# A change to a kernel

A Trainium2 kernel in Tile for eight cores. Each change is traced through the code before it is run; then its result is given, and at the end why.

## The reference

~~~python
import numpy as np
import jax
import jax.numpy as jnp
def _softmax(x, axis=-1):
    return jax.nn.softmax(x, axis=axis)
def _gelu(x):
    return jax.nn.gelu(x, approximate=True)
def _silu(x):
    return jax.nn.silu(x)
def _sigmoid(x):
    return jax.nn.sigmoid(x)
def _layernorm(x, axis=-1, eps=1e-05):
    m = jnp.mean(x, axis=axis, keepdims=True)
    v = jnp.var(x, axis=axis, keepdims=True)
    return (x - m) / jnp.sqrt(v + eps)
def _scatter_add(tgt, idx, src, axis=0):
    return tgt.at[idx].add(src)
def _segment_sum(src, seg, n):
    return jax.ops.segment_sum(src, seg, n)
kernel_name = 'mk_adj_ffn_d1_adj_r2_facdbe'
def setup_float32(seed: int=0):
    np.random.seed(seed)
    _w = jnp.asarray
    def _rec_inputs():
        import jax
        import jax.numpy as jnp
        _gk = jax.random.key(0)
        x = -8.776e-05 + 1 * jax.random.normal(jax.random.fold_in(_gk, 1), (10000, 128), jnp.float32)
        _a = jax.random.bernoulli(jax.random.fold_in(_gk, 2), 0.0004, (10000, 10000))
        _a = jnp.logical_or(_a, jnp.eye(10000, dtype=bool))
        _af = _a.astype(jnp.float32)
        _af = _af * jax.random.uniform(jax.random.fold_in(_gk, 3), (10000, 10000), jnp.float32, 0.05, 1)
        adj = _af
        return (x, adj)
    x, adj = _rec_inputs()
    def _L0_gnn_setup():
        import jax, jax.numpy as jnp
        import numpy as np
        N_USER = 10000
        N_ITEM = 10000
        HID = 128
        key = jax.random.key(0)
        k1, k2, k3, k4, k5, k6, k7 = jax.random.split(key, 7)
        scale = 1.0 / np.sqrt(HID)
        return {'user_feat': jax.random.normal(k1, (N_USER, HID), dtype=jnp.float32), 'item_feat': jax.random.normal(k2, (N_ITEM, HID), dtype=jnp.float32), 'adj': jax.random.uniform(k3, (N_USER, N_ITEM), dtype=jnp.float32), 'W_item': jax.random.uniform(k4, (HID, HID), dtype=jnp.float32, minval=-scale, maxval=scale), 'b_item': jax.random.uniform(k5, (HID,), dtype=jnp.float32, minval=-scale, maxval=scale), 'W_user': jax.random.uniform(k6, (HID, HID), dtype=jnp.float32, minval=-scale, maxval=scale), 'b_user': jax.random.uniform(k7, (HID,), dtype=jnp.float32, minval=-scale, maxval=scale)}
    _L0_gnn_all = _L0_gnn_setup()
    _L0_gnn_in = {k: v for k, v in _L0_gnn_all.items() if k in ('item_feat', 'W_item', 'b_item', 'W_user', 'b_user')}
    del _L0_gnn_all
    def _L0_ffn_setup():
        import jax, jax.numpy as jnp
        import numpy as np
        TOP_K = 2
        LN_EPS = 1e-05
        key = jax.random.key(0)
        ks = jax.random.split(key, 8)
        B, S, D, E, H = (16, 512, 128, 8, 512)
        x = jax.random.normal(ks[0], (B, S, D), dtype=jnp.float32)
        Wr = jax.random.normal(ks[1], (D, E), dtype=jnp.float32) * 0.1
        br = jnp.zeros((E,), dtype=jnp.float32)
        ln_g = jnp.ones((E, D), dtype=jnp.float32)
        ln_b = jnp.zeros((E, D), dtype=jnp.float32)
        W1 = jax.random.normal(ks[2], (E, D, H), dtype=jnp.float32) * (1.0 / np.sqrt(D))
        b1 = jnp.zeros((E, H), dtype=jnp.float32)
        W2 = jax.random.normal(ks[3], (E, H, D), dtype=jnp.float32) * (1.0 / np.sqrt(H))
        b2 = jnp.zeros((E, D), dtype=jnp.float32)
        return {'x': x, 'Wr': Wr, 'br': br, 'ln_g': ln_g, 'ln_b': ln_b, 'W1': W1, 'b1': b1, 'W2': W2, 'b2': b2}
    _L0_ffn_all = _L0_ffn_setup()
    _L0_ffn_in = {k: v for k, v in _L0_ffn_all.items() if k in ('Wr', 'br', 'ln_g', 'ln_b', 'W1', 'b1', 'W2', 'b2')}
    del _L0_ffn_all
    return {'x': x, 'adj': adj, 'L0_gnn_item_feat': _L0_gnn_in['item_feat'], 'L0_gnn_W_item': _L0_gnn_in['W_item'], 'L0_gnn_b_item': _L0_gnn_in['b_item'], 'L0_gnn_W_user': _L0_gnn_in['W_user'], 'L0_gnn_b_user': _L0_gnn_in['b_user'], 'L0_ffn_Wr': _L0_ffn_in['Wr'], 'L0_ffn_br': _L0_ffn_in['br'], 'L0_ffn_ln_g': _L0_ffn_in['ln_g'], 'L0_ffn_ln_b': _L0_ffn_in['ln_b'], 'L0_ffn_W1': _L0_ffn_in['W1'], 'L0_ffn_b1': _L0_ffn_in['b1'], 'L0_ffn_W2': _L0_ffn_in['W2'], 'L0_ffn_b2': _L0_ffn_in['b2']}
def reference_float32(x, adj, L0_gnn_item_feat, L0_gnn_W_item, L0_gnn_b_item, L0_gnn_W_user, L0_gnn_b_user, L0_ffn_Wr, L0_ffn_br, L0_ffn_ln_g, L0_ffn_ln_b, L0_ffn_W1, L0_ffn_b1, L0_ffn_W2, L0_ffn_b2):
    import jax
    import jax.numpy as jnp
    def _L0_gnn_ref(user_feat, item_feat, adj, W_item, b_item, W_user, b_user):
        import jax, jax.numpy as jnp
        import numpy as np
        N_USER = 10000
        N_ITEM = 10000
        HID = 128
        h = item_feat @ W_item.T + b_item
        b = user_feat @ W_user.T + b_user
        return jax.nn.relu(adj @ h + b)
    def _L0_ffn_ref(x, Wr, br, ln_g, ln_b, W1, b1, W2, b2):
        import jax, jax.numpy as jnp
        import numpy as np
        TOP_K = 2
        LN_EPS = 1e-05
        B, S, D = x.shape
        N = B * S
        xt = x.reshape(N, D)
        logits = xt @ Wr + br
        probs = jax.nn.softmax(logits, axis=-1)
        top_p, top_idx = jax.lax.top_k(probs, TOP_K)
        weights = top_p / top_p.sum(axis=-1, keepdims=True)
        mu = xt.mean(axis=-1, keepdims=True)
        var = ((xt - mu) ** 2).mean(axis=-1, keepdims=True)
        xn = (xt - mu) * jax.lax.rsqrt(var + LN_EPS)
        xe = xn[None, :, :] * ln_g[:, None, :] + ln_b[:, None, :]
        h = jax.nn.gelu(jnp.einsum('end,edh->enh', xe, W1) + b1[:, None, :], approximate=False)
        y = jnp.einsum('enh,ehd->end', h, W2) + b2[:, None, :]
        y_tok = jnp.transpose(y, (1, 0, 2))
        sel = jnp.take_along_axis(y_tok, top_idx[:, :, None], axis=1)
        out = (weights[:, :, None] * sel).sum(axis=1)
        return out.reshape(B, S, D)
    x = x + _L0_gnn_ref(_layernorm(x, axis=-1), L0_gnn_item_feat, adj, L0_gnn_W_item, L0_gnn_b_item, L0_gnn_W_user, L0_gnn_b_user)
    x = x + _L0_ffn_ref(_layernorm(x, axis=-1)[None], L0_ffn_Wr, L0_ffn_br, L0_ffn_ln_g, L0_ffn_ln_b, L0_ffn_W1, L0_ffn_b1, L0_ffn_W2, L0_ffn_b2)[0]
    return x
_drawn_inputs = setup_float32
def setup_float32(seed=0):
    import zlib
    import numpy as np
    out = dict(_drawn_inputs(seed))
    spreads = {'L0_ffn_br': (0.0, 0.1),
     'L0_ffn_ln_g': (1.0, 0.2),
     'L0_ffn_ln_b': (0.0, 0.1),
     'L0_ffn_b1': (0.0, 0.1),
     'L0_ffn_b2': (0.0, 0.1)}
    factors = {}
    for name, (base, spread) in spreads.items():
        noise = np.random.default_rng([zlib.crc32(name.encode()), seed]).standard_normal(out[name].shape)
        drawn = base * np.exp(spread * noise) if base else spread * noise
        out[name] = jnp.asarray(drawn.astype(out[name].dtype))
    for name, factor in factors.items():
        out[name] = (out[name] * factor).astype(out[name].dtype)
    return out
def setup_inputs():
    return {k: jnp.asarray(v).astype(jnp.bfloat16) for k, v in setup_float32(0).items()}
def reference(**inputs):
    out = reference_float32(**{k: v.astype(jnp.float32) for k, v in inputs.items()})
    return jax.tree.map(lambda v: v.astype(jnp.bfloat16), out)
~~~

## The kernel

This version passes the check below.

~~~python
import concourse.bass as bass
from concourse import mybir
from concourse.masks import make_identity
BF = mybir.dt.bfloat16
F32 = mybir.dt.float32
U32 = mybir.dt.uint32
ACTF = mybir.ActivationFunctionType
OP = mybir.AluOpType
ALL = ("core_a", "core_b", "hbm")
NR = 1250
P = 125
NCH = 10
NB = 39
GW = NB * 64
REM = 4 * GW
D = 128
E = 8
H = 512
EPS = 1e-5
def input_shard_spec():
    return {"x": (ALL, None), "adj": (ALL, None)}
def kernel(tc, ins, outs):
    nc = tc.nc
    x, adj, item = ins["x"], ins["adj"], ins["L0_gnn_item_feat"]
    w_item, b_item = ins["L0_gnn_W_item"], ins["L0_gnn_b_item"]
    w_user, b_user = ins["L0_gnn_W_user"], ins["L0_gnn_b_user"]
    wr, br = ins["L0_ffn_Wr"], ins["L0_ffn_br"]
    ln_g, ln_b = ins["L0_ffn_ln_g"], ins["L0_ffn_ln_b"]
    w1, b1, w2, b2 = ins["L0_ffn_W1"], ins["L0_ffn_b1"], ins["L0_ffn_W2"], ins["L0_ffn_b2"]
    out = outs[0]
    adj_v = adj[:, :].rearrange("(p c) j -> p c j", c=NCH)
    with (
        tc.sbuf_pool(name="const", bufs=1) as cp,
        tc.sbuf_pool(name="atp", bufs=2) as atp,
        tc.sbuf_pool(name="work", bufs=2) as wp,
        tc.sbuf_pool(name="small", bufs=3) as sp,
        tc.psum_pool(name="zp", bufs=2) as zp,
        tc.psum_pool(name="hp", bufs=3) as hp,
        tc.psum_pool(name="yp", bufs=2) as yp,
        tc.psum_pool(name="mp", bufs=1) as mp,
    ):
        raws = [cp.tile([128, 4, GW], BF, name=f"raw{i}") for i in range(3)]
        for i in range(3):
            (nc.vector if i == 0 else nc.gpsimd).memset(raws[i][:, 3, :], 0.0)
        ident = cp.tile([128, 128], BF, name="ident")
        make_identity(nc, ident[:])
        xs = cp.tile([P, NCH, D], BF, name="xs")
        nc.scalar.dma_start(out=xs[:], in_=x[:, :].rearrange("(p c) d -> p c d", c=NCH))
        wi_n = cp.tile([128, 128], BF, name="wi_n")
        nc.scalar.dma_start(out=wi_n[:], in_=w_item[:, :])
        wu_n = cp.tile([128, 128], BF, name="wu_n")
        nc.scalar.dma_start(out=wu_n[:], in_=w_user[:, :])
        bi_bc = cp.tile([128, D], BF, name="bi_bc")
        nc.scalar.dma_start(out=bi_bc[:], in_=b_item[:].partition_broadcast(128))
        bu = cp.tile([1, D], BF, name="bu")
        nc.scalar.dma_start(out=bu[:], in_=b_user[:].partition_broadcast(1))
        br_bc = cp.tile([128, E], BF, name="br_bc")
        nc.scalar.dma_start(out=br_bc[:], in_=br[:].partition_broadcast(128))
        wr_s = cp.tile([128, E], BF, name="wr_s")
        nc.scalar.dma_start(out=wr_s[:], in_=wr[:, :])
        b2_s = cp.tile([E, D], BF, name="b2_s")
        nc.scalar.dma_start(out=b2_s[:], in_=b2[:, :])
        lng_n = cp.tile([E, D], BF, name="lng_n")
        nc.scalar.dma_start(out=lng_n[:], in_=ln_g[:, :])
        lnb_n = cp.tile([E, D], BF, name="lnb_n")
        nc.scalar.dma_start(out=lnb_n[:], in_=ln_b[:, :])
        b1_t = cp.tile([128, E, 4], BF, name="b1_t")
        nc.scalar.dma_start(out=b1_t[:], in_=b1[:, :].rearrange("e (p c) -> p e c", c=4))
        arem = cp.tile([P, NCH, 16], BF, name="arem")
        nc.scalar.dma_start(out=arem[:], in_=adj_v[:, :, REM : REM + 16])
        itr = cp.tile([16, 130], BF, name="itr")
        nc.gpsimd.memset(itr[:, 0:1], 1.0)
        nc.gpsimd.memset(itr[:, 129:130], 0.0)
        nc.scalar.dma_start(out=itr[:, 1:129], in_=item[REM : REM + 16, :])
        itm = cp.tile([128, NB, 258], BF, name="itm")
        nc.gpsimd.memset(itm[:, :, 0:1], 1.0)
        nc.gpsimd.memset(itm[:, :, 257:258], 1.0)
        for g in range(4):
            nc.sync.dma_start(
                out=itm[32 * g : 32 * g + 32, :, 1:257],
                in_=item[g * GW : (g + 1) * GW, :].rearrange("(b r q) d -> r b (q d)", r=32, q=2),
            )
        def load(c):
            r = raws[c % 3]
            for g in range(4):
                src = adj_v[:, c, g * GW : (g + 1) * GW]
                nc.sync.dma_start(
                    out=r[32 * g : 32 * g + 32, 0:3, :], in_=src[0:96].rearrange("(t u) j -> u t j", u=32)
                )
                nc.sync.dma_start(out=r[32 * g : 32 * g + 29, 3, :], in_=src[96:125])
        ats = [None] * NCH
        def transp(c):
            r = raws[c % 3]
            at = atp.tile([128, NB, 128, 2], BF, name="at")
            ats[c] = at
            v = at[:].bitcast(F32).rearrange("p b u o -> p b (u o)")
            for t in range(4):
                nc.vector.transpose(v[:, :, 32 * t : 32 * t + 32], r[:, t, :].bitcast(F32))
        load(0)
        load(1)
        w1_s = cp.tile([128, E, H], BF, name="w1_s")
        nc.sync.dma_start(out=w1_s[:], in_=w1[:, :, :].rearrange("e d h -> d e h"))
        w2_s = cp.tile([128, E, 4, D], BF, name="w2_s")
        nc.sync.dma_start(out=w2_s[:], in_=w2[:, :, :].rearrange("e (p c) d -> p e c d", c=4))
        iota8 = cp.tile([128, E], F32, name="iota8")
        nc.gpsimd.iota(iota8[:], [[1, E]], base=0, channel_multiplier=0, allow_small_or_imprecise_dtypes=True)
        halfs = cp.tile([128, 2], F32, name="halfs")
        nc.gpsimd.memset(halfs[:, 0:1], -0.5)
        nc.gpsimd.memset(halfs[:, 1:2], 0.5)
        mhalf = cp.tile([128, NCH], F32, name="mhalf")
        nc.gpsimd.memset(mhalf[:], -0.5)
        ones1 = cp.tile([1, 128], BF, name="ones1")
        nc.gpsimd.memset(ones1[:], 1.0)
        def pe_t(dst, src, k, m, eng=None):
            ps = mp.tile([128, 128], BF, name="m")
            nc.tensor.transpose(ps[:k, :m], src, ident[:m, :m])
            if eng is None:
                nc.scalar.copy(dst, ps[:k, :m])
            else:
                eng.tensor_copy(dst, ps[:k, :m])
        wiT = cp.tile([128, 128], BF, name="wiT")
        pe_t(wiT[:], wi_n[:], 128, 128)
        wuT = cp.tile([128, 128], BF, name="wuT")
        pe_t(wuT[:], wu_n[:], 128, 128)
        lngT = cp.tile([128, E], F32, name="lngT")
        pe_t(lngT[:], lng_n[:], 128, E)
        lnbT = cp.tile([128, E], BF, name="lnbT")
        pe_t(lnbT[:], lnb_n[:], 128, E)
        aremT = cp.tile([16, NCH, 128], BF, name="aremT")
        for c in range(NCH):
            pe_t(aremT[:, c, :P], arem[:, c, :], 16, P)
        st0 = cp.tile([P, NCH, 6], F32, name="st0")
        mv0 = cp.tile([P, NCH, 2], F32, name="mv0")
        for c in range(NCH):
            nc.vector.bn_stats(st0[:, c, :], xs[:, c, :])
        for c in range(NCH):
            nc.vector.bn_aggr(mv0[:, c, :], st0[:, c, :])
        ve0 = cp.tile([P, NCH], F32, name="ve0")
        nc.gpsimd.tensor_scalar(out=ve0[:], in0=mv0[:, :, 1], scalar1=EPS, scalar2=None, op0=OP.add)
        r0 = cp.tile([P, NCH], F32, name="r0")
        nc.gpsimd.tensor_tensor(out=r0[:], in0=ve0[:], in1=mhalf[:P, :], op=OP.pow)
        xn0T = cp.tile([128, NCH, 128], BF, name="xn0T")
        for c in range(NCH):
            xn0 = sp.tile([P, D], BF, name="xn0")
            nc.vector.tensor_scalar(
                out=xn0[:], in0=xs[:, c, :], scalar1=mv0[:, c, 0:1], scalar2=r0[:, c : c + 1],
                op0=OP.subtract, op1=OP.mult,
            )
            pe_t(xn0T[:, c, :P], xn0[:], 128, P)
        w1p = cp.tile([128, E, 4, 128], BF, name="w1p")
        b1p = cp.tile([128, E * 4], F32, name="b1p")
        def prep_ffn():
            pb = mp.tile([128, E * 4], F32, name="m")
            for e in range(E):
                wv = w1_s[:, e, :].rearrange("d (p c) -> d c p", c=4)
                for k in range(4):
                    nc.tensor.matmul(pb[:, 4 * e + k : 4 * e + k + 1], wv[:, k, :], lnbT[:, e : e + 1], start=True, stop=True)
                nc.gpsimd.tensor_scalar(
                    out=w1p[:, e, :, :], in0=wv, scalar1=lngT[:, e : e + 1], scalar2=None, op0=OP.mult
                )
            nc.vector.tensor_tensor(out=b1p[:], in0=pb[:], in1=b1_t[:].rearrange("p e c -> p (e c)"), op=OP.add)
        zs = [None] * NCH
        def agg(c):
            z = zp.tile([P, 130], F32, name="z")
            zs[c] = z
            at = ats[c]
            nc.tensor.matmul(z[:, :], aremT[:, c, :P], itr[:], start=True, stop=False)
            for b in range(NB):
                nc.tensor.matmul(z[:, 0:129], at[:, b, 0:P, 0], itm[:, b, 0:129], start=False, stop=False)
                nc.tensor.matmul(z[:, 1:130], at[:, b, 0:P, 1], itm[:, b, 129:258], start=False, stop=(b == NB - 1))
        outb = cp.tile([128, NCH, D], BF, name="outb")
        xnTs, ws, x1s = [None] * NCH, [None] * NCH, [None] * NCH
        def post(c, xnT):
            z = zs[c]
            rs = sp.tile([P, 1], F32, name="rs")
            nc.vector.tensor_scalar(out=rs[:], in0=z[:, 0:1], scalar1=z[:, 129:130], scalar2=None, op0=OP.add)
            zb = sp.tile([P, D], BF, name="zb")
            nc.scalar.copy(zb[:], z[:, 1:129])
            zT = sp.tile([128, P], BF, name="zT")
            pe_t(zT[:], zb[:], 128, P)
            pre = mp.tile([P, D], F32, name="m")
            nc.tensor.matmul(pre[:], xn0T[:, c, :P], wuT[:], start=True, stop=False)
            nc.tensor.matmul(pre[:], ones1[:, :P], bu[:], start=False, stop=False)
            nc.tensor.matmul(pre[:], zT[:], wiT[:], start=False, stop=True)
            t = sp.tile([P, D], F32, name="t")
            nc.vector.scalar_tensor_tensor(out=t[:], in0=bi_bc[:P, :], scalar=rs[:], in1=pre[:], op0=OP.mult, op1=OP.add)
            x1 = sp.tile([P, D], F32, name="x1", bufs=5)
            nc.vector.scalar_tensor_tensor(out=x1[:], in0=t[:], scalar=0.0, in1=xs[:, c, :], op0=OP.max, op1=OP.add)
            st = sp.tile([P, 6], F32, name="st")
            nc.vector.bn_stats(st[:], x1[:])
            mv = sp.tile([P, 2], F32, name="mv")
            nc.vector.bn_aggr(mv[:], st[:])
            ve = sp.tile([P, 1], F32, name="ve")
            nc.gpsimd.tensor_scalar(out=ve[:], in0=mv[:, 1:2], scalar1=EPS, scalar2=None, op0=OP.add)
            r1 = sp.tile([P, 1], F32, name="r1")
            nc.gpsimd.tensor_tensor(out=r1[:], in0=ve[:], in1=halfs[:P, 0:1], op=OP.pow)
            se = sp.tile([P, 1], F32, name="se")
            nc.gpsimd.tensor_scalar(out=se[:], in0=mv[:, 1:2], scalar1=r1[:], scalar2=r1[:], op0=OP.mult, op1=OP.mult)
            nc.gpsimd.tensor_scalar(out=se[:], in0=se[:], scalar1=EPS, scalar2=None, op0=OP.add)
            r2 = sp.tile([P, 2], F32, name="r2")
            nc.gpsimd.tensor_tensor(out=r2[:], in0=se[:].broadcast_to([P, 2]), in1=halfs[:P, :], op=OP.pow)
            r12 = sp.tile([P, 1], F32, name="r12")
            nc.gpsimd.tensor_tensor(out=r12[:], in0=r1[:], in1=r2[:, 0:1], op=OP.mult)
            xn = sp.tile([P, D], BF, name="xn")
            nc.vector.tensor_scalar(
                out=xn[:], in0=x1[:], scalar1=mv[:, 0:1], scalar2=r12[:], op0=OP.subtract, op1=OP.mult
            )
            pe_t(xnT, xn[:], 128, P)
            lg = mp.tile([P, E], F32, name="m")
            nc.tensor.matmul(lg[:], xnT, wr_s[:], start=True, stop=True)
            l = sp.tile([P, E], F32, name="l")
            nc.vector.scalar_tensor_tensor(out=l[:], in0=lg[:], scalar=r2[:, 1:2], in1=br_bc[:P, :], op0=OP.mult, op1=OP.add)
            m8 = sp.tile([P, E], F32, name="m8")
            i8 = sp.tile([P, E], U32, name="i8")
            nc.vector.max(m8[:], l[:])
            nc.vector.max_index(i8[:], m8[:], l[:])
            idf = sp.tile([P, 2], F32, name="idf")
            nc.gpsimd.tensor_copy(idf[:], i8[:, 0:2])
            dd = sp.tile([P, 1], F32, name="dd")
            nc.gpsimd.tensor_tensor(out=dd[:], in0=m8[:, 0:1], in1=m8[:, 1:2], op=OP.subtract)
            th = sp.tile([P, 1], F32, name="th")
            nc.scalar.activation(th[:], dd[:], ACTF.Tanh, scale=0.5)
            wa = sp.tile([P, 2], F32, name="wa")
            nc.gpsimd.tensor_scalar(out=wa[:, 0:1], in0=th[:], scalar1=0.5, scalar2=0.5, op0=OP.mult, op1=OP.add)
            nc.gpsimd.tensor_scalar(out=wa[:, 1:2], in0=th[:], scalar1=-0.5, scalar2=0.5, op0=OP.mult, op1=OP.add)
            o1 = sp.tile([P, E], F32, name="o1")
            nc.gpsimd.tensor_scalar(out=o1[:], in0=iota8[:P, :], scalar1=idf[:, 0:1], scalar2=wa[:, 0:1], op0=OP.is_equal, op1=OP.mult)
            o2 = sp.tile([P, E], F32, name="o2")
            nc.gpsimd.tensor_scalar(out=o2[:], in0=iota8[:P, :], scalar1=idf[:, 1:2], scalar2=wa[:, 1:2], op0=OP.is_equal, op1=OP.mult)
            w = sp.tile([P, E], F32, name="w", bufs=5)
            nc.gpsimd.tensor_tensor(out=w[:], in0=o1[:], in1=o2[:], op=OP.add)
            wb = sp.tile([P, E], BF, name="wb")
            nc.gpsimd.tensor_copy(wb[:], w[:])
            wT = sp.tile([E, P], BF, name="wT")
            pe_t(wT[:], wb[:], E, P)
            pb2 = mp.tile([P, D], F32, name="m")
            nc.tensor.matmul(pb2[:], wT[:], b2_s[:], start=True, stop=True)
            acc = sp.tile([P, D], F32, name="acc", bufs=5)
            nc.vector.tensor_tensor(out=acc[:], in0=pb2[:], in1=x1[:], op=OP.add)
            ws[c], x1s[c] = w, acc
        def ffn(cs, xnT):
            n = len(cs)
            for e in range(E):
                hT = wp.tile([128, 4, n, P], BF, name="hT")
                for k2 in range(2):
                    h = hp.tile([128, 2, 256], F32, name="h")
                    for kk in range(2):
                        k = 2 * k2 + kk
                        hv = h[:, kk, 0 : n * P]
                        nc.tensor.matmul(hv, w1p[:, e, k, :], xnT[:].rearrange("p n u -> p (n u)"), start=True, stop=True)
                        nc.scalar.activation(
                            hT[:, k, :, :].rearrange("p n u -> p (n u)"), hv, ACTF.Gelu,
                            bias=b1p[:, 4 * e + k : 4 * e + k + 1],
                        )
                y = yp.tile([P, n, D], F32, name="y")
                for i, c in enumerate(cs):
                    for k in range(4):
                        nc.tensor.matmul(y[:, i, :], hT[:, k, i, :], w2_s[:, e, k, :], start=(k == 0), stop=(k == 3))
                for i, c in enumerate(cs):
                    dst = outb[:P, c, :] if e == E - 1 else x1s[c][:]
                    nc.vector.scalar_tensor_tensor(
                        out=dst, in0=y[:, i, :], scalar=ws[c][:, e : e + 1], in1=x1s[c][:], op0=OP.mult, op1=OP.add
                    )
        transp(0)
        prep_ffn()
        for c in range(NCH):
            if c + 2 < NCH:
                load(c + 2)
            if c + 1 < NCH:
                transp(c + 1)
            agg(c)
            if c % 2 == 0:
                xnT2 = wp.tile([128, 2, P], BF, name="xnT")
            post(c, xnT2[:, c % 2, :])
            if c % 2 == 1:
                ffn([c - 1, c], xnT2)
        every = cp.tile([128, 8, NCH, D], BF, name="every")
        with tc.collective(replica_groups=[list(range(8))], shared_outs=[every[:]], sems=1) as cc:
            (recv,) = cc.sems
            inc = cc.remote_dma_broadcast_einops(every[:P], outb[:P], remote_sem=recv, repeat="R p c d -> S p R c d")
            cc.wait_inc(recv, inc, acquire=[every[:]])
        nc.sync.dma_start(out=out[:, :].rearrange("(r p c) d -> p r c d", r=8, c=NCH), in_=every[:P])
~~~

## The check

Each version is built for the chip and then run in the instruction-level simulator with its race detector on. The run must end, and the outputs must be finite and agree with the reference within bounds. A version can fail by a data race, a semaphore race, a deadlock, NaN or inf, wrong values, a read of memory that it has not written, or a refusal by the build. The simulator fills memory that was never written with NaN and refuses most reads of bytes that still belong to an earlier tile. Tile gives a tile its slot at its first write; tiles of one tag take their slots in the order in which the code first writes them, while other ready work may be reordered; a deadlock over slots is found when the kernel is built.

## Change 1, to the kernel above

~~~diff
--- before.py
+++ after.py
@@ -6,8 +6,11 @@
 U32 = mybir.dt.uint32
 ACTF = mybir.ActivationFunctionType
 OP = mybir.AluOpType
+ET = mybir.EngineType
 ALL = ("core_a", "core_b", "hbm")
 NR = 1250
+NRAW = 3
+NAT = 2
 P = 125
 NCH = 10
 NB = 39
@@ -31,29 +34,58 @@
     adj_v = adj[:, :].rearrange("(p c) j -> p c j", c=NCH)
     with (
         tc.sbuf_pool(name="const", bufs=1) as cp,
-        tc.sbuf_pool(name="atp", bufs=2) as atp,
-        tc.sbuf_pool(name="work", bufs=2) as wp,
-        tc.sbuf_pool(name="small", bufs=3) as sp,
+        tc.sbuf_pool(name="work", bufs=3) as wp,
+        tc.sbuf_pool(name="small", bufs=2) as sp,
         tc.psum_pool(name="zp", bufs=2) as zp,
-        tc.psum_pool(name="hp", bufs=3) as hp,
+        tc.psum_pool(name="hp", bufs=2) as hp,
         tc.psum_pool(name="yp", bufs=2) as yp,
-        tc.psum_pool(name="mp", bufs=1) as mp,
+        tc.psum_pool(name="mp", bufs=2) as mp,
+        tc.manual_schedule(engines={ET.PE, ET.Activation, ET.DVE, ET.SP, ET.Pool}),
     ):
-        raws = [cp.tile([128, 4, GW], BF, name=f"raw{i}") for i in range(3)]
-        for i in range(3):
-            (nc.vector if i == 0 else nc.gpsimd).memset(raws[i][:, 3, :], 0.0)
+        raws = [cp.tile([128, 4, GW], BF, name=f"raw{i}") for i in range(NRAW)]
+        ats = [cp.tile([128, NB, 128, 2], BF, name=f"at{i}") for i in range(NAT)]
+        for i in range(NRAW):
+            (nc.vector if i < 2 else nc.gpsimd).memset(raws[i][:, 3, :], 0.0)
+        itm = cp.tile([128, NB, 258], BF, name="itm")
+        nc.gpsimd.memset(itm[:, :, 0:1], 1.0)
+        nc.gpsimd.memset(itm[:, :, 257:258], 1.0)
         ident = cp.tile([128, 128], BF, name="ident")
         make_identity(nc, ident[:])
+        def load_item(b0, b1):
+            for g in range(4):
+                nc.sync.dma_start(
+                    out=itm[32 * g : 32 * g + 32, b0:b1, 1:257],
+                    in_=item[g * GW + 64 * b0 : g * GW + 64 * b1, :].rearrange("(b r q) d -> r b (q d)", r=32, q=2),
+                )
+        def load(c, b0=0, b1=NB):
+            r = raws[c % NRAW]
+            for g in range(4):
+                s = adj_v[:, c, g * GW + 64 * b0 : g * GW + 64 * b1]
+                nc.sync.dma_start(
+                    out=r[32 * g : 32 * g + 32, 0:3, 64 * b0 : 64 * b1], in_=s[0:96].rearrange("(t u) j -> u t j", u=32)
+                )
+                nc.sync.dma_start(out=r[32 * g : 32 * g + 29, 3, 64 * b0 : 64 * b1], in_=s[96:125])
+        def transp(c, t, b0=0, b1=NB):
+            v = ats[c % NAT][:].bitcast(F32).rearrange("p b u o -> p b (u o)")
+            nc.vector.transpose(
+                v[:, b0:b1, 32 * t : 32 * t + 32], raws[c % NRAW][:, t, 64 * b0 : 64 * b1].bitcast(F32)
+            )
         xs = cp.tile([P, NCH, D], BF, name="xs")
         nc.scalar.dma_start(out=xs[:], in_=x[:, :].rearrange("(p c) d -> p c d", c=NCH))
         wi_n = cp.tile([128, 128], BF, name="wi_n")
         nc.scalar.dma_start(out=wi_n[:], in_=w_item[:, :])
         wu_n = cp.tile([128, 128], BF, name="wu_n")
         nc.scalar.dma_start(out=wu_n[:], in_=w_user[:, :])
+        arem = cp.tile([P, NCH, 16], BF, name="arem")
+        nc.scalar.dma_start(out=arem[:], in_=adj_v[:, :, REM : REM + 16])
+        itr = cp.tile([16, 130], BF, name="itr")
+        nc.gpsimd.memset(itr[:, 0:1], 1.0)
+        nc.gpsimd.memset(itr[:, 129:130], 0.0)
+        nc.scalar.dma_start(out=itr[:, 1:129], in_=item[REM : REM + 16, :])
         bi_bc = cp.tile([128, D], BF, name="bi_bc")
         nc.scalar.dma_start(out=bi_bc[:], in_=b_item[:].partition_broadcast(128))
-        bu = cp.tile([1, D], BF, name="bu")
-        nc.scalar.dma_start(out=bu[:], in_=b_user[:].partition_broadcast(1))
+        bu_bc = cp.tile([128, D], BF, name="bu_bc")
+        nc.scalar.dma_start(out=bu_bc[:], in_=b_user[:].partition_broadcast(128))
         br_bc = cp.tile([128, E], BF, name="br_bc")
         nc.scalar.dma_start(out=br_bc[:], in_=br[:].partition_broadcast(128))
         wr_s = cp.tile([128, E], BF, name="wr_s")
@@ -66,214 +98,260 @@
         nc.scalar.dma_start(out=lnb_n[:], in_=ln_b[:, :])
         b1_t = cp.tile([128, E, 4], BF, name="b1_t")
         nc.scalar.dma_start(out=b1_t[:], in_=b1[:, :].rearrange("e (p c) -> p e c", c=4))
-        arem = cp.tile([P, NCH, 16], BF, name="arem")
-        nc.scalar.dma_start(out=arem[:], in_=adj_v[:, :, REM : REM + 16])
-        itr = cp.tile([16, 130], BF, name="itr")
-        nc.gpsimd.memset(itr[:, 0:1], 1.0)
-        nc.gpsimd.memset(itr[:, 129:130], 0.0)
-        nc.scalar.dma_start(out=itr[:, 1:129], in_=item[REM : REM + 16, :])
-        itm = cp.tile([128, NB, 258], BF, name="itm")
-        nc.gpsimd.memset(itm[:, :, 0:1], 1.0)
-        nc.gpsimd.memset(itm[:, :, 257:258], 1.0)
-        for g in range(4):
-            nc.sync.dma_start(
-                out=itm[32 * g : 32 * g + 32, :, 1:257],
-                in_=item[g * GW : (g + 1) * GW, :].rearrange("(b r q) d -> r b (q d)", r=32, q=2),
-            )
-        def load(c):
-            r = raws[c % 3]
-            for g in range(4):
-                src = adj_v[:, c, g * GW : (g + 1) * GW]
-                nc.sync.dma_start(
-                    out=r[32 * g : 32 * g + 32, 0:3, :], in_=src[0:96].rearrange("(t u) j -> u t j", u=32)
-                )
-                nc.sync.dma_start(out=r[32 * g : 32 * g + 29, 3, :], in_=src[96:125])
-        ats = [None] * NCH
-        def transp(c):
-            r = raws[c % 3]
-            at = atp.tile([128, NB, 128, 2], BF, name="at")
-            ats[c] = at
-            v = at[:].bitcast(F32).rearrange("p b u o -> p b (u o)")
-            for t in range(4):
-                nc.vector.transpose(v[:, :, 32 * t : 32 * t + 32], r[:, t, :].bitcast(F32))
-        load(0)
-        load(1)
+        HB = 20
+        load_item(0, HB)
+        load(0, 0, HB)
+        load_item(HB, NB)
+        load(0, HB, NB)
         w1_s = cp.tile([128, E, H], BF, name="w1_s")
         nc.sync.dma_start(out=w1_s[:], in_=w1[:, :, :].rearrange("e d h -> d e h"))
         w2_s = cp.tile([128, E, 4, D], BF, name="w2_s")
         nc.sync.dma_start(out=w2_s[:], in_=w2[:, :, :].rearrange("e (p c) d -> p e c d", c=4))
+        for c in range(1, NCH):
+            load(c)
         iota8 = cp.tile([128, E], F32, name="iota8")
         nc.gpsimd.iota(iota8[:], [[1, E]], base=0, channel_multiplier=0, allow_small_or_imprecise_dtypes=True)
-        halfs = cp.tile([128, 2], F32, name="halfs")
-        nc.gpsimd.memset(halfs[:, 0:1], -0.5)
-        nc.gpsimd.memset(halfs[:, 1:2], 0.5)
         mhalf = cp.tile([128, NCH], F32, name="mhalf")
         nc.gpsimd.memset(mhalf[:], -0.5)
-        ones1 = cp.tile([1, 128], BF, name="ones1")
-        nc.gpsimd.memset(ones1[:], 1.0)
-        def pe_t(dst, src, k, m, eng=None):
-            ps = mp.tile([128, 128], BF, name="m")
-            nc.tensor.transpose(ps[:k, :m], src, ident[:m, :m])
-            if eng is None:
-                nc.scalar.copy(dst, ps[:k, :m])
-            else:
-                eng.tensor_copy(dst, ps[:k, :m])
+        def mtile(shape, dt):
+            return mp.tile(shape, dt, name="m")
         wiT = cp.tile([128, 128], BF, name="wiT")
-        pe_t(wiT[:], wi_n[:], 128, 128)
         wuT = cp.tile([128, 128], BF, name="wuT")
-        pe_t(wuT[:], wu_n[:], 128, 128)
         lngT = cp.tile([128, E], F32, name="lngT")
-        pe_t(lngT[:], lng_n[:], 128, E)
         lnbT = cp.tile([128, E], BF, name="lnbT")
-        pe_t(lnbT[:], lnb_n[:], 128, E)
+        for dst, src, k in ((wiT, wi_n, 128), (wuT, wu_n, 128), (lngT, lng_n, E), (lnbT, lnb_n, E)):
+            ps = mtile([128, 128], BF)
+            nc.tensor.transpose(ps[:, :k], src[:], ident[:k, :k])
+            nc.scalar.copy(dst[:], ps[:, :k])
         aremT = cp.tile([16, NCH, 128], BF, name="aremT")
-        for c in range(NCH):
-            pe_t(aremT[:, c, :P], arem[:, c, :], 16, P)
+        for c0 in (0, 5):
+            ps = mtile([16, 5, 128], BF)
+            for c in range(5):
+                nc.tensor.transpose(ps[:, c, :P], arem[:, c0 + c, :], ident[:P, :P])
+            nc.scalar.copy(aremT[:, c0 : c0 + 5, :P], ps[:, :, :P])
         st0 = cp.tile([P, NCH, 6], F32, name="st0")
         mv0 = cp.tile([P, NCH, 2], F32, name="mv0")
         for c in range(NCH):
             nc.vector.bn_stats(st0[:, c, :], xs[:, c, :])
         for c in range(NCH):
             nc.vector.bn_aggr(mv0[:, c, :], st0[:, c, :])
-        ve0 = cp.tile([P, NCH], F32, name="ve0")
-        nc.gpsimd.tensor_scalar(out=ve0[:], in0=mv0[:, :, 1], scalar1=EPS, scalar2=None, op0=OP.add)
         r0 = cp.tile([P, NCH], F32, name="r0")
-        nc.gpsimd.tensor_tensor(out=r0[:], in0=ve0[:], in1=mhalf[:P, :], op=OP.pow)
-        xn0T = cp.tile([128, NCH, 128], BF, name="xn0T")
-        for c in range(NCH):
-            xn0 = sp.tile([P, D], BF, name="xn0")
-            nc.vector.tensor_scalar(
-                out=xn0[:], in0=xs[:, c, :], scalar1=mv0[:, c, 0:1], scalar2=r0[:, c : c + 1],
+        nc.gpsimd.tensor_scalar(out=r0[:], in0=mv0[:, :, 1], scalar1=EPS, scalar2=None, op0=OP.add)
+        nc.gpsimd.tensor_tensor(out=r0[:], in0=r0[:], in1=mhalf[:P, :], op=OP.pow)
+        for t in range(4):
+            transp(0, t, 0, HB)
+        ub = cp.tile([P, NCH, D], F32, name="ub")
+        def user_part(c):
+            xf = sp.tile([P, D], F32, name="xf")
+            nc.gpsimd.tensor_scalar(
+                out=xf[:], in0=xs[:, c, :], scalar1=mv0[:, c, 0:1], scalar2=r0[:, c : c + 1],
                 op0=OP.subtract, op1=OP.mult,
             )
-            pe_t(xn0T[:, c, :P], xn0[:], 128, P)
+            hl = sp.tile([P, 2, D], BF, name="hl0")
+            nc.gpsimd.tensor_copy(hl[:, 0, :], xf[:])
+            nc.gpsimd.tensor_tensor(out=hl[:, 1, :], in0=xf[:], in1=hl[:, 0, :], op=OP.subtract)
+            ps = mtile([128, 2, 128], BF)
+            for i in range(2):
+                nc.tensor.transpose(ps[:, i, :P], hl[:, i, :], ident[:P, :P])
+            xT = sp.tile([128, 2, P], BF, name="xT0")
+            nc.scalar.copy(xT[:], ps[:, :, :P])
+            pu = mtile([P, D], F32)
+            for i in range(2):
+                nc.tensor.matmul(pu[:], xT[:, i, :], wuT[:], start=(i == 0), stop=(i == 1))
+            nc.vector.tensor_tensor(out=ub[:, c, :], in0=pu[:], in1=bu_bc[:P, :], op=OP.add)
         w1p = cp.tile([128, E, 4, 128], BF, name="w1p")
         b1p = cp.tile([128, E * 4], F32, name="b1p")
-        def prep_ffn():
-            pb = mp.tile([128, E * 4], F32, name="m")
+        def prep_w1(e):
+            wv = w1_s[:, e, :].rearrange("d (p c) -> d c p", c=4)
+            nc.gpsimd.tensor_scalar(
+                out=w1p[:, e, :, :], in0=wv, scalar1=lngT[:, e : e + 1], scalar2=None, op0=OP.mult
+            )
+        def prep_b1():
+            pb = mtile([128, E * 4], F32)
             for e in range(E):
                 wv = w1_s[:, e, :].rearrange("d (p c) -> d c p", c=4)
                 for k in range(4):
                     nc.tensor.matmul(pb[:, 4 * e + k : 4 * e + k + 1], wv[:, k, :], lnbT[:, e : e + 1], start=True, stop=True)
-                nc.gpsimd.tensor_scalar(
-                    out=w1p[:, e, :, :], in0=wv, scalar1=lngT[:, e : e + 1], scalar2=None, op0=OP.mult
-                )
             nc.vector.tensor_tensor(out=b1p[:], in0=pb[:], in1=b1_t[:].rearrange("p e c -> p (e c)"), op=OP.add)
         zs = [None] * NCH
-        def agg(c):
+        def agg_gen(c):
             z = zp.tile([P, 130], F32, name="z")
             zs[c] = z
-            at = ats[c]
+            at = ats[c % NAT]
             nc.tensor.matmul(z[:, :], aremT[:, c, :P], itr[:], start=True, stop=False)
             for b in range(NB):
                 nc.tensor.matmul(z[:, 0:129], at[:, b, 0:P, 0], itm[:, b, 0:129], start=False, stop=False)
+                yield
                 nc.tensor.matmul(z[:, 1:130], at[:, b, 0:P, 1], itm[:, b, 129:258], start=False, stop=(b == NB - 1))
+                yield
+        def take(g, n):
+            if g is None:
+                return
+            for _ in range(n):
+                if next(g, 0) == 0:
+                    return
         outb = cp.tile([128, NCH, D], BF, name="outb")
-        xnTs, ws, x1s = [None] * NCH, [None] * NCH, [None] * NCH
-        def post(c, xnT):
-            z = zs[c]
+        S = [dict() for _ in range(NCH)]
+        def post0(c):
+            s, z = S[c], zs[c]
+            hl = s["hl"] = sp.tile([P, 2, D], BF, name="hl")
+            nc.scalar.copy(hl[:, 0, :], z[:, 1:129])
             rs = sp.tile([P, 1], F32, name="rs")
             nc.vector.tensor_scalar(out=rs[:], in0=z[:, 0:1], scalar1=z[:, 129:130], scalar2=None, op0=OP.add)
-            zb = sp.tile([P, D], BF, name="zb")
-            nc.scalar.copy(zb[:], z[:, 1:129])
-            zT = sp.tile([128, P], BF, name="zT")
-            pe_t(zT[:], zb[:], 128, P)
-            pre = mp.tile([P, D], F32, name="m")
-            nc.tensor.matmul(pre[:], xn0T[:, c, :P], wuT[:], start=True, stop=False)
-            nc.tensor.matmul(pre[:], ones1[:, :P], bu[:], start=False, stop=False)
-            nc.tensor.matmul(pre[:], zT[:], wiT[:], start=False, stop=True)
+            nc.vector.tensor_tensor(out=hl[:, 1, :], in0=z[:, 1:129], in1=hl[:, 0, :], op=OP.subtract)
+            t0 = s["t0"] = sp.tile([P, D], F32, name="t0")
+            nc.gpsimd.tensor_scalar(out=t0[:], in0=bi_bc[:P, :], scalar1=rs[:], scalar2=None, op0=OP.mult)
+            nc.gpsimd.tensor_tensor(out=t0[:], in0=t0[:], in1=ub[:, c, :], op=OP.add)
+        def post1(c):
+            s = S[c]
+            ps = mtile([128, 2, 128], BF)
+            for i in range(2):
+                nc.tensor.transpose(ps[:, i, :P], s["hl"][:, i, :], ident[:P, :P])
+            zT = s["zT"] = sp.tile([128, 2, P], BF, name="zT")
+            nc.scalar.copy(zT[:], ps[:, :, :P])
+        def post2(c):
+            s = S[c]
+            pre = mtile([P, D], F32)
+            for i in range(2):
+                nc.tensor.matmul(pre[:], s["zT"][:, i, :], wiT[:], start=(i == 0), stop=(i == 1))
             t = sp.tile([P, D], F32, name="t")
-            nc.vector.scalar_tensor_tensor(out=t[:], in0=bi_bc[:P, :], scalar=rs[:], in1=pre[:], op0=OP.mult, op1=OP.add)
-            x1 = sp.tile([P, D], F32, name="x1", bufs=5)
+            nc.vector.tensor_tensor(out=t[:], in0=pre[:], in1=s["t0"][:], op=OP.add)
+            x1 = s["x1"] = sp.tile([P, D], F32, name="x1", bufs=3)
             nc.vector.scalar_tensor_tensor(out=x1[:], in0=t[:], scalar=0.0, in1=xs[:, c, :], op0=OP.max, op1=OP.add)
             st = sp.tile([P, 6], F32, name="st")
             nc.vector.bn_stats(st[:], x1[:])
             mv = sp.tile([P, 2], F32, name="mv")
             nc.vector.bn_aggr(mv[:], st[:])
-            ve = sp.tile([P, 1], F32, name="ve")
-            nc.gpsimd.tensor_scalar(out=ve[:], in0=mv[:, 1:2], scalar1=EPS, scalar2=None, op0=OP.add)
-            r1 = sp.tile([P, 1], F32, name="r1")
-            nc.gpsimd.tensor_tensor(out=r1[:], in0=ve[:], in1=halfs[:P, 0:1], op=OP.pow)
-            se = sp.tile([P, 1], F32, name="se")
-            nc.gpsimd.tensor_scalar(out=se[:], in0=mv[:, 1:2], scalar1=r1[:], scalar2=r1[:], op0=OP.mult, op1=OP.mult)
-            nc.gpsimd.tensor_scalar(out=se[:], in0=se[:], scalar1=EPS, scalar2=None, op0=OP.add)
-            r2 = sp.tile([P, 2], F32, name="r2")
-            nc.gpsimd.tensor_tensor(out=r2[:], in0=se[:].broadcast_to([P, 2]), in1=halfs[:P, :], op=OP.pow)
-            r12 = sp.tile([P, 1], F32, name="r12")
-            nc.gpsimd.tensor_tensor(out=r12[:], in0=r1[:], in1=r2[:, 0:1], op=OP.mult)
-            xn = sp.tile([P, D], BF, name="xn")
+            q = sp.tile([P, 2], F32, name="q")
+            nc.gpsimd.tensor_scalar(out=q[:, 0:1], in0=mv[:, 1:2], scalar1=EPS, scalar2=None, op0=OP.add)
+            nc.gpsimd.tensor_scalar(out=q[:, 1:2], in0=mv[:, 1:2], scalar1=1.0 + EPS, scalar2=EPS * EPS, op0=OP.mult, op1=OP.add)
+            r = sp.tile([P, 2], F32, name="r")
+            nc.gpsimd.tensor_tensor(out=r[:], in0=q[:], in1=mhalf[:P, 0:2], op=OP.pow)
+            xf = sp.tile([P, D], F32, name="xf1")
             nc.vector.tensor_scalar(
-                out=xn[:], in0=x1[:], scalar1=mv[:, 0:1], scalar2=r12[:], op0=OP.subtract, op1=OP.mult
-            )
-            pe_t(xnT, xn[:], 128, P)
-            lg = mp.tile([P, E], F32, name="m")
-            nc.tensor.matmul(lg[:], xnT, wr_s[:], start=True, stop=True)
+                out=xf[:], in0=x1[:], scalar1=mv[:, 0:1], scalar2=r[:, 1:2], op0=OP.subtract, op1=OP.mult
+            )
+            ir = s["ir"] = sp.tile([P, 1], F32, name="ir")
+            nc.gpsimd.tensor_scalar(out=ir[:], in0=q[:, 1:2], scalar1=r[:, 1:2], scalar2=r[:, 0:1], op0=OP.mult, op1=OP.mult)
+            xh = s["xh"] = sp.tile([P, 2, D], BF, name="xh")
+            nc.scalar.copy(xh[:, 0, :], xf[:])
+            nc.gpsimd.tensor_tensor(out=xh[:, 1, :], in0=xf[:], in1=xh[:, 0, :], op=OP.subtract)
+        def post3(c):
+            s = S[c]
+            ps = mtile([128, 2, 128], BF)
+            for i in range(2):
+                nc.tensor.transpose(ps[:, i, :P], s["xh"][:, i, :], ident[:P, :P])
+            xT = s["xT"] = sp.tile([128, 2, P], BF, name="xT")
+            nc.scalar.copy(xT[:], ps[:, :, :P])
+        def post4(c):
+            s = S[c]
+            lg = mtile([P, E], F32)
+            for i in range(2):
+                nc.tensor.matmul(lg[:], s["xT"][:, i, :], wr_s[:], start=(i == 0), stop=(i == 1))
             l = sp.tile([P, E], F32, name="l")
-            nc.vector.scalar_tensor_tensor(out=l[:], in0=lg[:], scalar=r2[:, 1:2], in1=br_bc[:P, :], op0=OP.mult, op1=OP.add)
+            nc.vector.scalar_tensor_tensor(out=l[:], in0=lg[:], scalar=s["ir"][:], in1=br_bc[:P, :], op0=OP.mult, op1=OP.add)
             m8 = sp.tile([P, E], F32, name="m8")
             i8 = sp.tile([P, E], U32, name="i8")
             nc.vector.max(m8[:], l[:])
             nc.vector.max_index(i8[:], m8[:], l[:])
-            idf = sp.tile([P, 2], F32, name="idf")
-            nc.gpsimd.tensor_copy(idf[:], i8[:, 0:2])
             dd = sp.tile([P, 1], F32, name="dd")
             nc.gpsimd.tensor_tensor(out=dd[:], in0=m8[:, 0:1], in1=m8[:, 1:2], op=OP.subtract)
             th = sp.tile([P, 1], F32, name="th")
             nc.scalar.activation(th[:], dd[:], ACTF.Tanh, scale=0.5)
+            idf = sp.tile([P, 2], F32, name="idf")
+            nc.gpsimd.tensor_copy(idf[:], i8[:, 0:2])
             wa = sp.tile([P, 2], F32, name="wa")
             nc.gpsimd.tensor_scalar(out=wa[:, 0:1], in0=th[:], scalar1=0.5, scalar2=0.5, op0=OP.mult, op1=OP.add)
             nc.gpsimd.tensor_scalar(out=wa[:, 1:2], in0=th[:], scalar1=-0.5, scalar2=0.5, op0=OP.mult, op1=OP.add)
-            o1 = sp.tile([P, E], F32, name="o1")
-            nc.gpsimd.tensor_scalar(out=o1[:], in0=iota8[:P, :], scalar1=idf[:, 0:1], scalar2=wa[:, 0:1], op0=OP.is_equal, op1=OP.mult)
-            o2 = sp.tile([P, E], F32, name="o2")
-            nc.gpsimd.tensor_scalar(out=o2[:], in0=iota8[:P, :], scalar1=idf[:, 1:2], scalar2=wa[:, 1:2], op0=OP.is_equal, op1=OP.mult)
-            w = sp.tile([P, E], F32, name="w", bufs=5)
-            nc.gpsimd.tensor_tensor(out=w[:], in0=o1[:], in1=o2[:], op=OP.add)
-            wb = sp.tile([P, E], BF, name="wb")
+            o = sp.tile([P, 2, E], F32, name="o")
+            for i in range(2):
+                nc.gpsimd.tensor_scalar(
+                    out=o[:, i, :], in0=iota8[:P, :], scalar1=idf[:, i : i + 1], scalar2=wa[:, i : i + 1], op0=OP.is_equal, op1=OP.mult
+                )
+            w = s["w"] = sp.tile([P, E], F32, name="w", bufs=3)
+            nc.gpsimd.tensor_tensor(out=w[:], in0=o[:, 0, :], in1=o[:, 1, :], op=OP.add)
+            wb = s["wb"] = sp.tile([P, E], BF, name="wb")
             nc.gpsimd.tensor_copy(wb[:], w[:])
-            wT = sp.tile([E, P], BF, name="wT")
-            pe_t(wT[:], wb[:], E, P)
-            pb2 = mp.tile([P, D], F32, name="m")
-            nc.tensor.matmul(pb2[:], wT[:], b2_s[:], start=True, stop=True)
-            acc = sp.tile([P, D], F32, name="acc", bufs=5)
-            nc.vector.tensor_tensor(out=acc[:], in0=pb2[:], in1=x1[:], op=OP.add)
-            ws[c], x1s[c] = w, acc
-        def ffn(cs, xnT):
-            n = len(cs)
-            for e in range(E):
-                hT = wp.tile([128, 4, n, P], BF, name="hT")
-                for k2 in range(2):
-                    h = hp.tile([128, 2, 256], F32, name="h")
-                    for kk in range(2):
-                        k = 2 * k2 + kk
-                        hv = h[:, kk, 0 : n * P]
-                        nc.tensor.matmul(hv, w1p[:, e, k, :], xnT[:].rearrange("p n u -> p (n u)"), start=True, stop=True)
-                        nc.scalar.activation(
-                            hT[:, k, :, :].rearrange("p n u -> p (n u)"), hv, ACTF.Gelu,
-                            bias=b1p[:, 4 * e + k : 4 * e + k + 1],
-                        )
-                y = yp.tile([P, n, D], F32, name="y")
-                for i, c in enumerate(cs):
-                    for k in range(4):
-                        nc.tensor.matmul(y[:, i, :], hT[:, k, i, :], w2_s[:, e, k, :], start=(k == 0), stop=(k == 3))
-                for i, c in enumerate(cs):
-                    dst = outb[:P, c, :] if e == E - 1 else x1s[c][:]
-                    nc.vector.scalar_tensor_tensor(
-                        out=dst, in0=y[:, i, :], scalar=ws[c][:, e : e + 1], in1=x1s[c][:], op0=OP.mult, op1=OP.add
-                    )
-        transp(0)
-        prep_ffn()
+        def post5(c):
+            s = S[c]
+            ps = mtile([E, 128], BF)
+            nc.tensor.transpose(ps[:, :P], s["wb"][:], ident[:P, :P])
+            wT = s["wT"] = sp.tile([E, P], BF, name="wT")
+            nc.scalar.copy(wT[:], ps[:, :P])
+        def post6(c):
+            s = S[c]
+            pb2 = mtile([P, D], F32)
+            nc.tensor.matmul(pb2[:], s["wT"][:], b2_s[:], start=True, stop=True)
+            acc = s["acc"] = sp.tile([P, D], F32, name="acc", bufs=3)
+            nc.vector.tensor_tensor(out=acc[:], in0=pb2[:], in1=s["x1"][:], op=OP.add)
+        def mm1(c, e):
+            s = S[c]
+            h = hp.tile([128, 4, P], F32, name="h")
+            hT = s["hT", e] = wp.tile([128, 4, P], BF, name="hT")
+            for k in range(4):
+                nc.tensor.matmul(h[:, k, :], w1p[:, e, k, :], s["xT"][:, 0, :], start=True, stop=True)
+            if c >= NCH - 2 and e % 2 == 0:
+                hb = wp.tile([128, 4, P], F32, name="hb", bufs=2)
+                nc.vector.tensor_tensor(
+                    out=hb[:], in0=h[:], in1=b1p[:, 4 * e : 4 * e + 4].unsqueeze(2).broadcast_to([128, 4, P]), op=OP.add
+                )
+                nc.scalar.activation(hT[:], hb[:], ACTF.Gelu)
+            else:
+                for k in range(4):
+                    nc.scalar.activation(hT[:, k, :], h[:, k, :], ACTF.Gelu, bias=b1p[:, 4 * e + k : 4 * e + k + 1])
+        def mm2(c, e):
+            s = S[c]
+            y = yp.tile([P, D], F32, name="y")
+            for k in range(4):
+                nc.tensor.matmul(y[:], s["hT", e][:, k, :], w2_s[:, e, k, :], start=(k == 0), stop=(k == 3))
+            dst = outb[:P, c, :] if e == E - 1 else s["acc"][:]
+            nc.vector.scalar_tensor_tensor(
+                out=dst, in0=y[:], scalar=s["w"][:, e : e + 1], in1=s["acc"][:], op0=OP.mult, op1=OP.add
+            )
+        user_part(0)
+        g0 = agg_gen(0)
+        take(g0, 2 * HB)
+        for t in range(4):
+            transp(0, t, HB, NB)
+        for c in range(1, 4):
+            user_part(c)
+        take(g0, 99)
+        post0(0)
+        for t in range(4):
+            transp(1, t)
+        post1(0)
+        post2(0)
+        post3(0)
+        post4(0)
+        prep_b1()
+        for e in range(E):
+            prep_w1(e)
+        g1 = agg_gen(1)
+        take(g1, 99)
+        post5(0)
+        post6(0)
+        for c in range(4, NCH):
+            user_part(c)
+        for t in range(4):
+            transp(2, t)
         for c in range(NCH):
-            if c + 2 < NCH:
-                load(c + 2)
-            if c + 1 < NCH:
-                transp(c + 1)
-            agg(c)
-            if c % 2 == 0:
-                xnT2 = wp.tile([128, 2, P], BF, name="xnT")
-            post(c, xnT2[:, c % 2, :])
-            if c % 2 == 1:
-                ffn([c - 1, c], xnT2)
+            g = agg_gen(c + 2) if c + 2 < NCH else None
+            n = c + 1 if c + 1 < NCH else None
+            tr = c + 3 if c + 3 < NCH else None
+            for e in range(E + 1):
+                if e < E:
+                    mm1(c, e)
+                if n is not None and e == 0:
+                    post0(n)
+                take(g, 9)
+                if e >= 1:
+                    mm2(c, e - 1)
+                if n is not None and e in (1, 2, 4, 5, 7, 8):
+                    {1: post1, 2: post2, 4: post3, 5: post4, 7: post5, 8: post6}[e](n)
+                if tr is not None and e in (1, 3, 5, 7):
+                    transp(tr, e // 2)
+                take(g, 9)
+            take(g, 99)
         every = cp.tile([128, 8, NCH, D], BF, name="every")
         with tc.collective(replica_groups=[list(range(8))], shared_outs=[every[:]], sems=1) as cc:
             (recv,) = cc.sems
~~~

### Trace

1. Hunks in order.
   - Constants: `ET`, `NRAW = 3` and `NAT = 2` are added.
   - Pools: `atp` goes; `work` becomes 3, `small` 2, `hp` 2 and `mp` 2. `tc.manual_schedule` names all five engines.
   - The `at` buffers become two const tiles, `at0` and `at1`, indexed by `c % NAT`.
   - `load`, `load_item` and `transp` take block ranges; `transp` does one `t` per call.
   - `load(0)` is split at `HB = 20`. Then `for c in range(1, NCH): load(c)` stands in the preamble, and the `load(c + 2)` in the main loop is removed.
   - `user_part` builds `ub`; `bu_bc` replaces `bu` and `ones1`. Values are split into high and low bf16 halves (`hl`, `xh`).
   - `post` becomes `post0` to `post6`; `ffn` becomes `mm1` and `mm2`; `agg` becomes a generator drained by `take`.

2. PSUM space. `z` is 520 B, `h` is 4*125*4 = 2000 B, `y` is 512 B, and the largest `m` is 1280 B. Each tile is one bank, so 2+2+2+2 = 8 banks. It fits exactly.

3. SBUF space. Raws 3*19968 = 59904; ats 2*19968 = 39936; `itm` 20124; `w1_s`, `w2_s` and `w1p` 24576; `every` 20480; `ub` 5120; `xs`, `outb` and `aremT` 7680. These make 177820 B. Other constants add some 4 KB, `hT` and `hb` 7000 B, and `small` about 15 KB. The total is near 204 KB of the roughly 213 KB usable per partition. No overflow.

4. Can the PSUM and small-pool slots close a cycle when every engine keeps code order?
   - `z`: trip c runs `post0(c+1)`, the last reader of z(c+1), before the first `take` of g(c+2). z(c+2) takes the slot of z(c), read one trip earlier.
   - `xT`: bufs 2. `post3(n)` writes xT(c+1) at e = 4 while `mm1(c, e)` still reads xT(c); xT(c-1) is finished.
   - `hT`: bufs 3, with `mm1(c,e)` written before `mm2(c,e-1)`. Two are live.
   - `x1`, `w` and `acc` have 3 slots and at most two live users each.
   - `m`: every tile is consumed before the next but one is allocated.
   
   Each slot's last use precedes its reuse in the code, so no cycle is found.

5. Generator counts. One `agg_gen` yields 2*39 = 78 times. `take(g0, 2*HB)` advances 40 steps, covering b = 0..19, which is what `transp(0, t, 0, HB)` supplies. `take(g0, 99)` drains the rest after `transp(0, t, HB, NB)`. In the loop each `e` advances 18, so g ends in e = 4. `next(g, 0) == 0` is met only on exhaustion, since a yield gives None.

6. The `ats` ring. `transp(c+3)` in trip c writes `ats[(c+1) % 2]`, whose reader agg(c+1) ended in the previous trip. `agg_gen(c+2)` reads the other buffer. For c = 0, agg(2) reads `at0`, written by `transp(2)` before the loop, while `transp(3)` writes `at1`. This ring holds.

7. The `raws` ring, with the same question: does each `transp(c, t)` come, in the code, after `load(c)` and before `load(c+3)`? In the old loop it did: trip c issued `load(c+2)` and then `transp(c+1)`. In the new code the order is `load(0, ...)`, then `load(1)` to `load(9)`, then constants and statistics, and only then the first `transp(0, t, 0, HB)`. Slot 0 receives chunks 0, 3, 6, 9; slot 1 receives 1, 4, 7; slot 2 receives 2, 5, 8. All of these writes are traced before any read of `raws`.

8. Might a wait hold `load(3)` back until `transp(0)` has read? `raws` are three const tiles, each created once, so no pool slot is released between chunks. Dependencies are RAW, WAR and WAW from the access history as instructions are recorded. When `load(3)` is recorded, `raws[0]` has no reader, only the memset and the writes of `load(0)`. `load(3)` is therefore ordered after `load(0)` (WAW) and after nothing that reads. When `transp(0, ...)` is recorded, the last writer of those bytes is `load(9)`, and it waits for that. No line in the diff defers a load: `load` calls `nc.sync.dma_start` directly.

9. By hand for t = 0..2: `transp(0)` reads `raws[0]` holding adjacency chunk 9. `transp(1)` reads chunk 7 from slot 1, and `transp(2)` chunk 8 from slot 2. In the loop `transp(3)` and `transp(6)` read chunk 9 again, `transp(4)` chunk 7, and `transp(5)` chunk 8. Only `transp(7)`, `transp(8)` and `transp(9)` read the intended chunk. For t = 3 the loads cover 29 rows per group and the memset zeros the rest, with the same last writers.

10. Effect. Chunks 0 to 6, or 875 of each core's 1250 rows, aggregate another chunk's sparse row. `aremT[:, c, :]` is still right, but it covers only 16 of 10000 columns. Each row has about five nonzeros of weight 0.05 to 1, so `adj @ h` gets unrelated items. The `relu` result added to `x` is wrong by its own size, and the routing and FFN inherit it. Values stay finite, for real adjacency data is read.

11. Is the overwriting a race? Same-slot loads carry WAW waits, and the transposes wait for the last write. The Trainium skill's DMA page says two DMAs through one engine are not ordered without a completion wait; Tile generates the semaphores. The accesses are ordered, to the wrong effect.

12. Arithmetic elsewhere. `q[:, 1]` = v(1+EPS)+EPS² is the product of both variances, so `r[:, 1]` is the combined factor; `ir` = q1*r1*r0 restores the single-norm scale for the logits. These agree with the reference.

13. Operands. GpSimd touches only SBUF: `t0`, `xh`, `ub`, `q`. VectorE sums take at most one PSUM tensor input each (`z` with `hl`, `h` with a broadcast `b1p`). Transposes write bf16 tiles from bf16 inputs. In `mm1` the four groups of one bank each start and stop, and ScalarE reads only after all four, so no partial sum is lost. The manual-schedule call itself is not shown in detail; nothing printed makes it illegal.

14. Weighing. The one fault found is certain on any schedule that respects the recorded dependencies: seven of ten chunks transpose the wrong adjacency rows. Space, slots and operand rules closed. The forecast is a run to the end with finite but wrong output.

Verdict before the run: it gives wrong values (chance of passing: 4 in 100).

### Result

The version gave wrong values.

~~~text
AssertionError: relative error 5.136579e-01 > 2e-2
assert 0.5136578644400659 < 0.02
~~~

## Trying a fix

Steps 7 to 9 found this fault. The relative error 5.136579e-01 against 2e-2 comes from chunks 0 to 6 transposing rows of chunks 7 to 9, because every `load(c)` is written before the first `transp`. Each reload must follow the last `transp` of its slot.

~~~diff
--- before.py
+++ after.py
@@ -108,5 +108,5 @@
         w2_s = cp.tile([128, E, 4, D], BF, name="w2_s")
         nc.sync.dma_start(out=w2_s[:], in_=w2[:, :, :].rearrange("e (p c) d -> p e c d", c=4))
-        for c in range(1, NCH):
+        for c in range(1, NRAW):
             load(c)
         iota8 = cp.tile([128, E], F32, name="iota8")
@@ -314,4 +314,5 @@
         for t in range(4):
             transp(0, t, HB, NB)
+        load(NRAW)
         for c in range(1, 4):
             user_part(c)
@@ -320,4 +321,5 @@
         for t in range(4):
             transp(1, t)
+        load(1 + NRAW)
         post1(0)
         post2(0)
@@ -335,4 +337,5 @@
         for t in range(4):
             transp(2, t)
+        load(2 + NRAW)
         for c in range(NCH):
             g = agg_gen(c + 2) if c + 2 < NCH else None
@@ -351,4 +354,6 @@
                 if tr is not None and e in (1, 3, 5, 7):
                     transp(tr, e // 2)
+                    if e == 7 and tr + NRAW < NCH:
+                        load(tr + NRAW)
                 take(g, 9)
             take(g, 99)
~~~

Chunks 0 to 2 load first, 3 to 5 after the transposes of 0 to 2, and 6 to 9 after those of 3 to 6 in trips 0 to 3. Each chunk is loaded once, between the two uses of its slot. The sync queue's new waits on VectorE are only for transposes whose loads stand earlier, so no cycle forms. No space is added. The remaining risk is a numeric fault that the large error hid. Chance of passing: 93 in 100.

The patched version passed the check.

The run confirms that reloading each slot after its last transpose gives right values, with no deadlock or race in the build and simulator; the patched version was not run on a chip. The patch cures the fault. It gives up the part of the change that issued all loads in the preamble: seven of them now wait for VectorE's reads. `load`, the split at `HB` and the rest of the change stay, and no other place needs mending. The hunks were not tested singly.

## Why change 1 failed

The rule comes from Tile's access-history dependencies: a read is ordered after the writes to its bytes recorded before it, and a write after the reads and writes of its bytes recorded before it, not after a read recorded later; a fixed const tile has no slot release to hold it back besides. The earlier kernel was protected by issuing `load(c + 2)` inside its loop, after the transposes that last read its slot. A chip would compute the same wrong rows (not run), since the recorded order itself is wrong.

The trace in hindsight. The forecast of wrong values was right; steps 7 to 9 hold and decided it. The failing run reached the comparison, so no fault of the space and slots checked in steps 2 to 4, nor the race asked about in step 11, came first. Step 13 left `tc.manual_schedule` open because its workings are not printed; the build took it. The patched version passed with the pools, the manual schedule and the split arithmetic unchanged, so no second fault lay behind the first in this check.

To carry over. When loads into a hand-indexed ring of fixed tiles are moved ahead of their readers, list per slot the writes recorded before each read; in a ring indexed by `c % NRAW`, each write of chunk `c + NRAW` must be written after the reads of chunk `c` on the bytes that it overwrites, so at most `NRAW` chunks can be loaded before the first reader, and each later load has its own readers to follow.
